# Start-up work of both phases: timeline numbers given names, initial fills cut down and reordered, expert weight loads split over two DMA queues

A Trainium2 kernel in raw Bass, reviewed for correctness before it was run.

## The reference

~~~python
import numpy as np
import jax
import jax.numpy as jnp
def _softmax(x, axis=-1):
    return jax.nn.softmax(x, axis=axis)
def _gelu(x):
    return jax.nn.gelu(x, approximate=True)
def _silu(x):
    return jax.nn.silu(x)
def _sigmoid(x):
    return jax.nn.sigmoid(x)
def _layernorm(x, axis=-1, eps=1e-05):
    m = jnp.mean(x, axis=axis, keepdims=True)
    v = jnp.var(x, axis=axis, keepdims=True)
    return (x - m) / jnp.sqrt(v + eps)
def _scatter_add(tgt, idx, src, axis=0):
    return tgt.at[idx].add(src)
def _segment_sum(src, seg, n):
    return jax.ops.segment_sum(src, seg, n)
kernel_name = 'mk_conv_attn_hybrid_d2_conv_nchw256_r4_55dfe7'
def setup_inputs(seed: int=0):
    np.random.seed(seed)
    _w = jnp.asarray
    def _rec_inputs():
        import jax
        import jax.numpy as jnp
        _gk = jax.random.key(seed)
        x = -0.0002091 + 1 * jax.random.normal(jax.random.fold_in(_gk, 1), (32, 64, 56, 56), jnp.float32)
        return x
    x = _rec_inputs()
    def _L0_conv_setup():
        import jax, jax.numpy as jnp
        import numpy as np
        key = jax.random.key(seed)
        k1, k2 = jax.random.split(key)
        x = jax.random.normal(k1, (32, 64, 56, 56), dtype=jnp.float32)
        fan_in = 64 * 3 * 3
        bound = 1.0 / np.sqrt(fan_in)
        weight = jax.random.uniform(k2, (64, 64, 3, 3), dtype=jnp.float32, minval=-bound, maxval=bound)
        return {'x': x, 'weight': weight}
    _L0_conv_all = _L0_conv_setup()
    _L0_conv_in = {k: v for k, v in _L0_conv_all.items() if k in ('weight',)}
    del _L0_conv_all
    def _L1_attn_setup():
        import jax, jax.numpy as jnp
        import numpy as np
        B, S, D, U = (8, 512, 64, 32)
        key = jax.random.key(seed)
        ks = jax.random.split(key, 5)
        inputs = jax.random.normal(ks[0], (B, S, D), dtype=jnp.float32)
        W_q = jax.random.normal(ks[1], (D, U), dtype=jnp.float32) * (1.0 / np.sqrt(D))
        W_k = jax.random.normal(ks[2], (D, U), dtype=jnp.float32) * (1.0 / np.sqrt(D))
        W_v = jax.random.normal(ks[3], (D, U), dtype=jnp.float32) * (1.0 / np.sqrt(D))
        W_o = jax.random.normal(ks[4], (U, D), dtype=jnp.float32) * (1.0 / np.sqrt(U))
        b_o = jnp.zeros((D,), dtype=jnp.float32)
        return {'inputs': inputs, 'W_q': W_q, 'W_k': W_k, 'W_v': W_v, 'W_o': W_o, 'b_o': b_o}
    _L1_attn_all = _L1_attn_setup()
    _L1_attn_in = {k: v for k, v in _L1_attn_all.items() if k in ('W_q', 'W_k', 'W_v', 'W_o', 'b_o')}
    del _L1_attn_all
    def _L1_ffn_setup():
        import jax, jax.numpy as jnp
        import numpy as np
        BN_EPS = 0.001
        def _bn(h, g, b, m, v):
            return g * (h - m) * jax.lax.rsqrt(v + BN_EPS) + b
        key = jax.random.key(seed)
        ks = jax.random.split(key, 8)
        B, F, Df = (64, 16, 64)
        E, H, D = (8, 64, 64)
        s1 = 1.0 / np.sqrt(Df)
        s2 = 1.0 / np.sqrt(H)
        return {'x': jax.random.normal(ks[0], (B, F, Df), jnp.float32), 'Wr': jax.random.normal(ks[1], (Df, E), jnp.float32) * s1, 'br': jnp.zeros((E,), jnp.float32), 'W1': jax.random.normal(ks[2], (E, Df, H), jnp.float32) * s1, 'b1': jnp.zeros((E, H), jnp.float32), 'g1': jnp.ones((E, H), jnp.float32), 'be1': jnp.zeros((E, H), jnp.float32), 'm1': jnp.zeros((E, H), jnp.float32), 'v1': jnp.ones((E, H), jnp.float32), 'W2': jax.random.normal(ks[3], (E, H, H), jnp.float32) * s2, 'b2': jnp.zeros((E, H), jnp.float32), 'g2': jnp.ones((E, H), jnp.float32), 'be2': jnp.zeros((E, H), jnp.float32), 'm2': jnp.zeros((E, H), jnp.float32), 'v2': jnp.ones((E, H), jnp.float32), 'Wo': jax.random.normal(ks[4], (E, H, D), jnp.float32) * s2, 'bo': jnp.zeros((E, D), jnp.float32)}
    _L1_ffn_all = _L1_ffn_setup()
    _L1_ffn_in = {k: v for k, v in _L1_ffn_all.items() if k in ('Wr', 'br', 'W1', 'b1', 'g1', 'be1', 'm1', 'v1', 'W2', 'b2', 'g2', 'be2', 'm2', 'v2', 'Wo', 'bo')}
    del _L1_ffn_all
    return {'x': x, 'L0_conv_weight': _L0_conv_in['weight'], 'L1_attn_W_q': _L1_attn_in['W_q'], 'L1_attn_W_k': _L1_attn_in['W_k'], 'L1_attn_W_v': _L1_attn_in['W_v'], 'L1_attn_W_o': _L1_attn_in['W_o'], 'L1_attn_b_o': _L1_attn_in['b_o'], 'L1_ffn_Wr': _L1_ffn_in['Wr'], 'L1_ffn_br': _L1_ffn_in['br'], 'L1_ffn_W1': _L1_ffn_in['W1'], 'L1_ffn_b1': _L1_ffn_in['b1'], 'L1_ffn_g1': _L1_ffn_in['g1'], 'L1_ffn_be1': _L1_ffn_in['be1'], 'L1_ffn_m1': _L1_ffn_in['m1'], 'L1_ffn_v1': _L1_ffn_in['v1'], 'L1_ffn_W2': _L1_ffn_in['W2'], 'L1_ffn_b2': _L1_ffn_in['b2'], 'L1_ffn_g2': _L1_ffn_in['g2'], 'L1_ffn_be2': _L1_ffn_in['be2'], 'L1_ffn_m2': _L1_ffn_in['m2'], 'L1_ffn_v2': _L1_ffn_in['v2'], 'L1_ffn_Wo': _L1_ffn_in['Wo'], 'L1_ffn_bo': _L1_ffn_in['bo']}
def reference(x, L0_conv_weight, L1_attn_W_q, L1_attn_W_k, L1_attn_W_v, L1_attn_W_o, L1_attn_b_o, L1_ffn_Wr, L1_ffn_br, L1_ffn_W1, L1_ffn_b1, L1_ffn_g1, L1_ffn_be1, L1_ffn_m1, L1_ffn_v1, L1_ffn_W2, L1_ffn_b2, L1_ffn_g2, L1_ffn_be2, L1_ffn_m2, L1_ffn_v2, L1_ffn_Wo, L1_ffn_bo):
    import jax
    import jax.numpy as jnp
    def _L0_conv_ref(x, weight):
        import jax, jax.numpy as jnp
        import numpy as np
        bw = jnp.sign(weight)
        out = jax.lax.conv_general_dilated(x, bw, window_strides=(1, 1), padding=((1, 1), (1, 1)), dimension_numbers=('NCHW', 'OIHW', 'NCHW'))
        return out
    def _L1_attn_ref(inputs, W_q, W_k, W_v, W_o, b_o):
        import jax, jax.numpy as jnp
        import numpy as np
        B, S, D, U = (8, 512, 64, 32)
        Q = jnp.einsum('bsd,du->bsu', inputs, W_q)
        K = jnp.einsum('bsd,du->bsu', inputs, W_k)
        V = jnp.einsum('bsd,du->bsu', inputs, W_v)
        scale = 1.0 / jnp.sqrt(jnp.asarray(U, dtype=inputs.dtype))
        attn = jnp.einsum('bqu,bku->bqk', Q, K) * scale
        w = jax.nn.softmax(attn, axis=-1)
        out = jnp.einsum('bqk,bku->bqu', w, V)
        return jnp.einsum('bsu,ud->bsd', out, W_o) + b_o + inputs
    def _L1_ffn_ref(x, Wr, br, W1, b1, g1, be1, m1, v1, W2, b2, g2, be2, m2, v2, Wo, bo):
        import jax, jax.numpy as jnp
        import numpy as np
        BN_EPS = 0.001
        def _bn(h, g, b, m, v):
            return g * (h - m) * jax.lax.rsqrt(v + BN_EPS) + b
        feat = jnp.mean(x, axis=0)
        w = jax.nn.softmax(feat @ Wr + br, axis=-1)
        h = jnp.einsum('bfd,edh->bfeh', x, W1) + b1
        h = jax.nn.relu(_bn(h, g1, be1, m1, v1))
        h = jnp.einsum('bfeh,ehk->bfek', h, W2) + b2
        h = jax.nn.relu(_bn(h, g2, be2, m2, v2))
        y = jnp.einsum('bfeh,ehd->bfed', h, Wo) + bo
        return jnp.einsum('bfed,fe->bfd', y, w)
    def _gn(v, G=32, eps=1e-05):
        B_, C_, H_, W_ = v.shape
        g = v.reshape(B_, G, C_ // G, H_, W_)
        m = jnp.mean(g, axis=(2, 3, 4), keepdims=True)
        s = jnp.var(g, axis=(2, 3, 4), keepdims=True)
        return ((g - m) / jnp.sqrt(s + eps)).reshape(v.shape)
    def _ln_c(v, eps=1e-06):
        m = jnp.mean(v, axis=1, keepdims=True)
        s = jnp.var(v, axis=1, keepdims=True)
        return (v - m) / jnp.sqrt(s + eps)
    def _ln_t(v, eps=1e-05):
        m = jnp.mean(v, axis=-1, keepdims=True)
        s = jnp.var(v, axis=-1, keepdims=True)
        return (v - m) / jnp.sqrt(s + eps)
    def _to_tokens(v):
        B_, C_, H_, W_ = v.shape
        return v.reshape(B_, C_, H_ * W_).transpose(0, 2, 1)
    def _from_tokens(t, like):
        B_, C_, H_, W_ = like.shape
        return t.transpose(0, 2, 1).reshape(B_, C_, H_, W_)
    x = x + _L0_conv_ref(_gn(x), L0_conv_weight)
    t = _to_tokens(x)
    t = t + _L1_attn_ref(_ln_t(t), L1_attn_W_q, L1_attn_W_k, L1_attn_W_v, L1_attn_W_o, L1_attn_b_o)
    t = t + _L1_ffn_ref(_ln_t(t), L1_ffn_Wr, L1_ffn_br, L1_ffn_W1, L1_ffn_b1, L1_ffn_g1, L1_ffn_be1, L1_ffn_m1, L1_ffn_v1, L1_ffn_W2, L1_ffn_b2, L1_ffn_g2, L1_ffn_be2, L1_ffn_m2, L1_ffn_v2, L1_ffn_Wo, L1_ffn_bo)
    x = _from_tokens(t, x)
    return x
_drawn_inputs = setup_inputs
def setup_inputs(seed=0):
    import zlib
    import numpy as np
    out = dict(_drawn_inputs(seed))
    spreads = {'L1_attn_b_o': (0.0, 0.8),
     'L1_ffn_br': (0.0, 0.8),
     'L1_ffn_b1': (0.0, 0.8),
     'L1_ffn_g1': (1.0, 0.6),
     'L1_ffn_be1': (0.0, 0.8),
     'L1_ffn_m1': (0.0, 0.8),
     'L1_ffn_v1': (1.0, 0.6),
     'L1_ffn_b2': (0.0, 2.0),
     'L1_ffn_g2': (1.0, 0.6),
     'L1_ffn_be2': (0.0, 2.0),
     'L1_ffn_m2': (0.0, 2.0),
     'L1_ffn_v2': (1.0, 0.6),
     'L1_ffn_bo': (0.0, 2.0)}
    factors = {'L1_attn_W_q': 8.0,
     'L1_attn_W_k': 8.0,
     'L1_attn_W_v': 8.0,
     'L1_attn_W_o': 8.0,
     'L1_ffn_Wr': 8.0,
     'L1_ffn_W1': 8.0,
     'L1_ffn_W2': 8.0,
     'L1_ffn_Wo': 7.396}
    for name, (base, spread) in spreads.items():
        noise = np.random.default_rng([zlib.crc32(name.encode()), seed]).standard_normal(out[name].shape)
        drawn = base * np.exp(spread * noise) if base else spread * noise
        out[name] = jnp.asarray(drawn.astype(out[name].dtype))
    for name, factor in factors.items():
        out[name] = (out[name] * factor).astype(out[name].dtype)
    return out
~~~

## The kernel before

This version passed the check below.

Parts that the change does not touch are left out, as marked.

~~~python
import numpy as np
import concourse.bass as bass
from concourse import mybir
from contextlib import ExitStack
F32, F32R = mybir.dt.float32, mybir.dt.float32r
ALU, ACT, AX = mybir.AluOpType, mybir.ActivationFunctionType, mybir.AxisListType
P = 128
C = 64
HW = 56
PAIRS = HW // 2
HALF = PAIRS * HW
S = 2 * HALF
U = 32
HID, EXP = 64, 8
EP = EXP // 2
CH = 4
CW = HALF // CH
CP = PAIRS // CH
QC = 8
QW = HALF // QC
KB = -(-S // P)
SP = KB * P
MC = 7
MW = S // MC
KS = 3 * U
MR = 4
NMR = -(-KB // MR)
AHEAD = 5
PADW = HW + 2
RB = -(-HALF // P)
RW = RB * P
SCALE = 1.0 / float(np.sqrt(U))
N_M0 = 4 * CH + AHEAD * MR * MC + AHEAD
N_M = 4 * CH + KB * MC + NMR
STEPS = KB + 1
SLOT = QC * STEPS
DVE_LAG = 0.3
VALUE_AFTER = 3.1
PIECE_STEP = 3
NORM_STEP = 2.5
PROJ_STEP = 2
PROJECT_AT = 4
DIVIDE_STEP = 1.4
CONV_AT, NORMS_AT, STATS_AT = 3, 10, 85
def timeline(lag):
    order = []
    for c in range(QC):
        for k in range(0, KB, 2):
            order.append((c * STEPS + k, "attend", "score", (c, k)))
            if k + 1 < KB:
                order.append((c * STEPS + k + 1, "attend", "score", (c, k + 1)))
            order.append((c * STEPS + k + VALUE_AFTER, "attend", "value", (c, k)))
        end, stage = ((c + 1) * STEPS, "attend") if c + 1 < QC else (0, "norms")
        order.append((end + 1.5, stage, "gather", (c,)))
        order.append((end + PROJECT_AT + lag, stage, "project", (c,)))
        order += [(end + PROJECT_AT + 1 + DIVIDE_STEP * n + lag, stage, "divide", (c, n)) for n in range(4)]
    at = NORMS_AT
    for kind, q in (("mean", 0), ("mean", 1), ("var", 0), ("mean", 2), ("var", 1), ("mean", 3), ("var", 2), ("var", 3)):
        order.append((at + lag, "norms", kind, (q,)))
        if kind == "var":
            order.append((at + 5 + lag, "norms", "hi", (q,)))
        at += NORM_STEP
    order += [(STATS_AT + 2.5 * m, "normalize", "stats", (m,)) for m in range(MC)]
    at = STATS_AT + 2.5 * MC
    order += [(at + 1, "normalize", "moments", ()), (at + 5 + lag, "normalize", "pair", ()), (at + 8 + lag, "normalize", "shift", ())]
    order += [(at + 12 + 4 * r + lag, "normalize", "pad", (r,)) for r in range(CH)]
    at = CONV_AT
    for kind, q in (("conv", 0), ("mean", 0), ("conv", 1), ("var", 0), ("mean", 1), ("conv", 2), ("var", 1), ("mean", 2),
                    ("conv", 3), ("var", 2), ("mean", 3), ("var", 3)):
        order.append((at + lag, "prepare", kind, (q,)))
        if kind == "var":
            order += [(at + 7 + PROJ_STEP * n, "prepare", "proj", (q, n)) for n in range(4)]
        at += PIECE_STEP
    order += [(at + 5 + 3 * n + lag, "prepare", "values", (n,)) for n in range(2)]
    border = at + 12
    ahead = AHEAD * MR
    for b in range(KB):
        start, blocks, places, stage = (border, ahead, SLOT - 6 - border, "prepare") if b < ahead else (0.5, KB - ahead, border - 6, "attend")
        for m in range(MC):
            place = start + (b % ahead * MC + m) * places / (blocks * MC)
            order.append((place, stage, "max", (b, m)))
        if b % MR == MR - 1 or b == KB - 1:
            order.append((place + 1.3, stage, "blockmax", (b // MR,)))
            order.append((place + 2.6, stage, "negate", (b // MR,)))
            order.append((place + 4.2, stage, "row", (b // MR,)))
    return sorted(order, key=lambda entry: entry[0])
def rows_needed(c):
    return -(-(c + 1) * 2 * QW // (P * MR))
class Place:
    def __init__(self, slot, use, after):
        self.slot, self.use, self.after = slot, use, after
    def m(self, n):
        return n if self.slot is None else self.slot.count(N_M, N_M0 + n)
    def bank(self):
        return (self.use + (0 if self.slot is None else self.slot.c * N_M + N_M0)) % 2
class Image:
    def __init__(self, c, t=None):
        self.c, self.t, self.parity = c, t, c % 2
    def count(self, per, n):
        return self.c * per + n if self.t is None else self.t * (2 * per) + (self.c * per + n)
    def number(self):
        return self.c if self.t is None else self.t * 2 + self.c
def wait(engine, semaphore, value):
    if not isinstance(value, int) or value > 0:
        engine.wait_ge(semaphore, value)
def wait_apart(engine, semaphore, value, passed):
    wait(engine, semaphore, value)
    engine.sem_inc(passed, 1)
ACT_LAG = 0.8
def walk(engine, images, lag, step):
    order = timeline(lag)
    def slot(normalize, prepare, attend, norms):
        stages = {"normalize": normalize, "prepare": prepare, "attend": attend, "norms": norms}
        uses, after = {}, {}
# ... lines 115 to 139 left out
def attention_phase(nc, images, x, conv_w, w_q, w_k, w_v, w_o, b_o, ident_in, block_in, pair_in, t2_dram, hi_dram, lo_dram, ident, feat):
# ... lines 141 to 143 left out
    with ctx:
        def sb(name, shape, dt=F32):
            return ctx.enter_context(nc.sbuf_tensor(name, shape, dt))
        def sem(name):
            return ctx.enter_context(nc.semaphore(name))
# ... lines 149 to 179 left out
        pb = [ctx.enter_context(nc.psum_tensor(f"bank{j}", [P, 512], F32)) for j in range(8)]
# ... lines 181 to 203 left out
        with nc.Block() as block1:
            @block1.sync
            def _(sp):
                def load(dst, src):
                    sp.dma_start(dst, src).then_inc(loaded_w, 16)
                sp.dma_start(conv_raw[:], conv_w.rearrange("o i a b -> o i (a b)")).then_inc(conv_loaded, 16)
                load(ident[:], ident_in)
                load(block[:], block_in)
                load(pair[:], pair_in)
                for h in range(2):
# ... lines 214 to 218 left out
                    load(bo_col[rows, :], b_o.rearrange("(c a) -> c a", a=1))
                sp.wait_ge(fills_done, 1)
                load(wo_st[0:U, :], w_o)
                load(wo_st[C:C + U, :], w_o)
                def fetch(image):
                    n = image.number()
                    if image.c or image.t is not None:
                        sp.wait_ge(pad_hi, image.count(CH, 0))
                        sp.wait_ge(pad_lo, image.count(CH, 0))
                        sp.wait_ge(tres_ready, image.count(CH, 0))
                    src = x_flat[bass.ds(n, 1)].rearrange("i c n -> (i c) n")
                    for h in range(2):
                        sp.dma_start(xin[h * C:(h + 1) * C, :], src).then_inc(x_loaded, 16)
                    for h in range(2):
                        sp.dma_start(xpk[h * C:(h + 1) * C, :].rearrange("c (r w) -> c r w", w=HW),
                                     x_rows[bass.ds(n, 1), h].rearrange("i c r w -> (i c) r w")).then_inc(xpk_loaded, 16)
                def store(image):
                    n, par = image.number(), image.parity
                    def to(dram):
                        return dram[bass.ds(n, 1)].rearrange("i a c n -> (i a c) n")
                    sp.wait_ge(t2_ready, image.count(4 * QC, 4 * QC))
                    sp.dma_start(to(t2_dram), t2[:, par, :]).then_inc(t2_stored, 16)
                    sp.wait_ge(hi_ready, image.count(CH, CH))
                    sp.dma_start(to(hi_dram), hi[:].bitcast(F32)).then_inc(hi_stored, 16)
                    sp.wait_ge(lo_ready, image.count(CH, CH))
                    sp.dma_start(to(lo_dram), lo[:].bitcast(F32)).then_inc(lo_stored, 16)
                fetch(Image(0))
                fetch(Image(1))
                fetch(Image(2))
                store(Image(0))
                fetch(Image(3))
                store(Image(1))
                loops = (images - 4) // 2
                with sp.Fori(0, loops) as t:
                    for j in range(2):
                        fetch(Image(4 + j, t))
                        store(Image(2 + j, t))
                store(Image(images - 2))
                store(Image(images - 1))
                sp.wait_ge(t2_stored, 16 * images)
                sp.wait_ge(hi_stored, 16 * images)
                sp.wait_ge(lo_stored, 16 * images)
            @block1.gpsimd
            def _(gp):
                gp.memset(wo_st[:], 0.0).then_inc(fills_done, 1)
                gp.memset(den_st[:], 0.0)
                gp.memset(pad[:].bitcast(F32), 0.0)
                gp.memset(conv_st[:].bitcast(F32), 0.0)
                gp.memset(eps5[:], 1e-5)
                gp.memset(neg_max[:].bitcast(F32), 0.0)
                gp.memset(feat[:], 0.0)
                gp.memset(probs[:], 0.0)
                for j in range(2):
                    gp.memset(qs[j][:].bitcast(F32), 0.0)
                    gp.memset(ks[j][:].bitcast(F32), 0.0)
                    gp.memset(vs[j][:, :, 0:U], 0.0)
                    gp.memset(vs[j][:, :, U + 1:C], 0.0)
                    last = gp.memset(vs[j][:, :, U:U + 1], 1.0)
                last.then_inc(fills_done, 1)
                gp.wait_ge(fills_done, 3)
                def step(stage, kind, im, place, *a):
                    if kind == "pad":
                        r, = a
                        rows = slice(r * HW // CH, (r + 1) * HW // CH)
                        cols = slice(r * S // CH, (r + 1) * S // CH)
                        wait_apart(gp, pad_hi, im.count(CH, r + 1), pool_passed)
                        gp.tensor_scalar(xin[:, cols], xin[:, cols], gs[:, 0:1], gb[:, 0:1], ALU.mult, ALU.add).then_inc(pool_chain, 1)
                        gp.wait_ge(pool_chain, im.count(CH, 1 + r))
                        inner = pad[C:P, 1 + rows.start:1 + rows.stop, 1:1 + HW]
                        gp.tensor_tensor(inner, xin[C:P, cols].rearrange("c (h w) -> c h w", w=HW), inner.bitcast(F32), ALU.subtract).then_inc(pad_lo, 1)
                        gp.wait_ge(pad_lo, im.count(CH, r + 1))
                    elif (stage, kind) == ("prepare", "var"):
                        q, = a
                        gp.wait_ge(rstd_ready, im.count(CH, q + 1))
                        gp.tensor_tensor(piece(xn, q), piece(xn, q), rstd[:, q % 2, :], ALU.mult).then_inc(xn_ready, 1)
                        gp.wait_ge(xn_ready, im.count(CH, q + 1))
                        gp.tensor_tensor(piece(base[:, im.parity, :], q), piece(tres, q), piece(xn, q), ALU.add).then_inc(base_ready, 1)
                    elif (stage, kind) == ("norms", "var"):
                        q, = a
                        gp.wait_ge(rstd2_ready, im.count(CH, q + 1))
                        gp.tensor_tensor(piece(xn2, q), piece(xn2, q), rstd2[:, q % 2, :], ALU.mult).then_inc(xn2_ready, 1)
                        gp.wait_ge(xn2_ready, im.count(CH, q + 1))
                        gp.tensor_tensor(piece(feat, q), piece(feat, q), piece(xn2, q), ALU.add).then_inc(feat_ready, 1)
                        gp.wait_ge(hi_ready, im.count(CH, q + 1))
                        if q == 0:
                            wait(gp, lo_stored, im.count(16, 0))
                        gp.tensor_tensor(piece(lo, q), piece(xn2, q), piece(hi, q).bitcast(F32), ALU.subtract).then_inc(lo_ready, 1)
                walk(gp, images, ACT_LAG, step)
            @block1.vector
            def _(dve):
                v = nc.vector
                dve.wait_ge(fills_done, 2)
                v.memset(den_st[U:U + 1, :], 1.0)
                v.memset(den_st[C + U:C + U + 1, :], 1.0)
                for j in range(2):
                    v.memset(ks[j][KS:KS + 1, 0:S].bitcast(F32), 1.0)
                    last = v.memset(vs[j][C:P, KB - 1, :], 0.0)
                last.then_inc(fills_done, 1)
                dve.wait_ge(conv_loaded, 16)
                by_tap = conv_raw[:].rearrange("o i t -> o t i")
                v.tensor_scalar(conv_neg[:], conv_raw[:], 0.0, None, ALU.is_lt).then_inc(dve_chain, 1)
                v.tensor_scalar(conv_raw[:], conv_raw[:], 0.0, None, ALU.is_gt).then_inc(dve_chain, 1)
                dve.wait_ge(dve_chain, 2)
                for h in range(2):
                    last = v.tensor_tensor(conv_sign[:, :, h, :], by_tap, conv_neg[:].rearrange("o i t -> o t i"), ALU.subtract)
                last.then_inc(signs_ready, 1)
                dve.wait_ge(loaded_w, 16 * (3 + 2 * 10 + 2))
                v.tensor_copy(ident_r[:], ident[:]).then_inc(setup, 1)
                for tap in range(9):
                    dy, dx = tap // 3, tap % 3
                    dve.wait_ge(conv_turned, tap + 1)
                    v.tensor_copy(conv_st[:, dy, dx, 0:C], m_bank[tap % 2][:, 0:C])
                    v.tensor_copy(conv_st[:, dy + 1, dx, C:P], m_bank[tap % 2][:, 0:C]).then_inc(weights_ready, 1)
                def step(stage, kind, im, place, *a):
                    par = im.parity
                    if kind == "max":
                        b, m = a
                        dve.wait_ge(m_done, place.m(place.use + 1))
                        v.tensor_reduce(part_max[:, b, m:m + 1], m_bank[place.bank()][:, 0:MW], AX.X, ALU.max).then_inc(m_used, 1)
                    elif kind == "blockmax":
                        r, = a
                        blocks = slice(r * MR, min((r + 1) * MR, KB))
                        dve.wait_ge(m_used, place.m(place.after))
                        v.tensor_reduce(block_max[:, blocks], part_max[:, blocks, :], AX.X, ALU.max).then_inc(negmax_ready, 1)
                    elif kind == "negate":
                        r, = a
                        blocks = slice(r * MR, min((r + 1) * MR, KB))
                        dve.wait_ge(negmax_ready, im.count(2 * NMR, 2 * r + 1))
                        v.tensor_scalar(neg_max[:, KS + blocks.start:KS + blocks.stop], block_max[:, blocks], -1.0, None, ALU.mult).then_inc(negmax_ready, 1)
                    elif kind == "row":
                        r, = a
                        n0, n1 = r * MR * P, min((r + 1) * MR * P, S)
                        dve.wait_ge(m_done, place.m(place.use + 1))
                        v.tensor_copy(qs[par][KS:KS + 1, n0:n1], m_bank[place.bank()][KS:KS + 1, 0:n1 - n0]).then_inc(m_used, 1)
                    elif stage == "normalize":
                        if kind == "stats":
                            m, = a
                            if m == 0:
                                dve.wait_ge(x_loaded, im.count(32, 32))
                            v.bn_stats(stats[:, m, :], xin[:, m * MW:(m + 1) * MW]).then_inc(dve_chain, 1)
                        elif kind == "moments":
                            wait_apart(dve, dve_chain, im.count(MC + 4, 2 + MC), dve_passed)
                            v.bn_aggr(mv[:], stats[:]).then_inc(dve_chain, 1)
                            dve.wait_ge(dve_chain, im.count(MC + 4, 2 + MC + 1))
                            v.tensor_copy(mv2[:, 0:1], mv[:, 0:1])
                            v.scalar_tensor_tensor(mv2[:, 1:2], mv[:, 0:1], mv[:, 0:1], mv[:, 1:2], ALU.mult, ALU.add).then_inc(moments_ready, 1)
                        elif kind == "pair":
                            dve.wait_ge(pair_done, im.count(1, 1))
                            v.tensor_copy(gm[:], x0[:, 0:2]).then_inc(dve_chain, 1)
                            dve.wait_ge(dve_chain, im.count(MC + 4, 2 + MC + 2))
                            v.tensor_tensor(gsq[:, 0:1], gm[:, 0:1], gm[:, 0:1], ALU.mult).then_inc(dve_chain, 1)
                            dve.wait_ge(dve_chain, im.count(MC + 4, 2 + MC + 3))
                            v.tensor_tensor(gvar[:, 0:1], gm[:, 1:2], gsq[:, 0:1], ALU.subtract).then_inc(gvar_ready, 1)
                        elif kind == "shift":
                            dve.wait_ge(gs_ready, im.count(1, 1))
                            v.tensor_scalar(gsq[:, 1:2], gm[:, 0:1], -1.0, None, ALU.mult).then_inc(dve_chain, 1)
                            dve.wait_ge(dve_chain, im.count(MC + 4, 2 + MC + 4))
                            v.tensor_tensor(gb[:, 0:1], gsq[:, 1:2], gs[:, 0:1], ALU.mult).then_inc(gb_ready, 1)
                    elif stage == "prepare":
# ... lines 378 to 387 left out
                        elif kind == "proj":
# ... lines 389 to 394 left out
                            dve.wait_ge(part_hi, im.count(4 * CH, 4 * q + n + 1))
                            v.tensor_tensor(dst, src, dst.bitcast(F32), ALU.subtract).then_inc(m_used, 1)
                    elif kind == "project":
                        c, = a
# ... lines 399 to 401 left out
                    elif kind == "divide":
# ... lines 403 to 411 left out
                        else:
                            v.scalar_tensor_tensor(t2[:, par, cols], onorm[:], bo_col[:, 0:1], base[:, par, cols], ALU.add, ALU.add).then_inc(t2_ready, 1)
                    elif stage == "norms" and kind == "mean":
                        q, = a
# ... lines 416 to 421 left out
            def _(act):
                s = nc.scalar
                act.preload_act_table_set("natural_log_exp_and_others")
                act.wait_ge(fills_done, 3)
                def step(stage, kind, im, place, *a):
                    par = im.parity
                    if stage == "normalize":
# ... lines 429 to 442 left out
                    elif stage == "prepare":
# ... lines 444 to 453 left out
                        elif kind == "proj":
                            q, n = a
                            src = m_bank[place.bank()][0:KS, 0:CW]
                            if n < 2:
                                src = src.rearrange("p (c i) -> p c i", i=QW)
                            act.wait_ge(m_done, place.m(place.use + 1))
                            s.activation(proj_cols((qs, ks)[n // 2][par], slice(0, KS), q, n), src, ACT.Copy).then_inc(part_hi, 1)
                        elif kind == "values":
                            n, = a
# ... lines 463 to 468 left out
                    elif kind == "score":
                        c, k = a
                        n = c * KB + k
                        act.wait_ge(s_done, im.count(QC * KB, n + 1))
                        s.activation(probs[:, n % 4, :], s_bank[n % 3][:, 0:2 * QW], ACT.Exp, scale=SCALE).then_inc(p_ready, 1)
                    elif kind == "gather":
                        c, = a
# ... lines 476 to 494 left out
            def _(pe):
# ... lines 496 to 498 left out
                for tap in range(9):
                    if tap >= 2:
                        pe.wait_ge(weights_ready, tap - 1)
                    mm(m_bank[tap % 2][:, 0:C], conv_sign[:, tap, :, :].rearrange("o h i -> o (h i)"), ident[0:C, 0:C], start=True, stop=True).then_inc(conv_turned, 1)
                pe.wait_ge(weights_ready, 9)
                pe.wait_ge(setup, 1)
                def step(stage, kind, im, place, *a):
                    par = im.parity
                    if kind == "max":
                        b, m = a
                        if (b, m) == (0, 0):
                            pe.wait_ge(m_used, place.m(place.use))
                        wait(pe, m_used, place.m(place.use - 1))
                        mm(m_bank[place.bank()][:, 0:MW], qs[par][0:KS, b * P:(b + 1) * P], ks[par][0:KS, m * MW:(m + 1) * MW], start=True, stop=True).then_inc(m_done, 1)
                    elif kind == "row":
                        r, = a
                        pe.wait_ge(negmax_ready, im.count(2 * NMR, 2 * r + 2))
                        wait(pe, m_used, place.m(place.use - 1))
                        for b in range(r * MR, min((r + 1) * MR, KB)):
                            last = mm(m_bank[place.bank()][0:KS + 1, b % MR * P:(b % MR + 1) * P], neg_max[:, b:b + KS + 1], ident_r[:], start=True, stop=True)
                        last.then_inc(m_done, 1)
                    elif kind == "score":
                        c, k = a
                        if k == 0:
                            wait(pe, m_used, place.m(place.after))
                        if k % 2 and k >= 3:
                            pe.wait_ge(p_ready, im.count(QC * KB, c * KB + k - 2))
                        mm(s_bank[(c * KB + k) % 3][:, 0:2 * QW], ks[par][0:KS + 1, k * P:(k + 1) * P], qs[par][0:KS + 1, c * 2 * QW:(c + 1) * 2 * QW],
                           start=True, stop=True).then_inc(s_done, 1)
                    elif kind == "value":
                        c, k = a
                        if k == 0:
                            wait(pe, o_saved, im.count(QC, c))
                        pe.wait_ge(p_ready, im.count(QC * KB, c * KB + min(k + 2, KB)))
                        for h in range(2):
                            half = slice(h * C, (h + 1) * C)
# ... lines 535 to 551 left out
                    elif stage == "norms" and kind != "divide":
                        q, = a
                        if kind == "mean":
# ... lines 555 to 558 left out
                            else:
                                pe.wait_ge(rln2_ready, im.count(CH, q - 1))
                            mm(x1[:, 0:CW], block[:], piece(t2[:, par, :], q), start=True, stop=True).then_inc(mean2_done, 1)
                        elif kind == "var":
                            if q < 3:
# ... lines 564 to 566 left out
                            pe.wait_ge(sq2_ready, im.count(CH, q + 1))
                            mm(x1[:, 0:CW], block[:], sq2[:, q % 2, :], start=True, stop=True).then_inc(var2_done, 1)
                    elif kind == "pair":
                        pe.wait_ge(moments_ready, im.count(1, 1))
                        wait(pe, v_ready, im.count(2, 0))
                        mm(x0[:, 0:2], pair[:], mv2[:], start=True, stop=True).then_inc(pair_done, 1)
                    elif kind == "conv":
                        q, = a
# ... lines 575 to 585 left out
                    elif kind == "mean":
                        q, = a
                        pe.wait_ge(tres_ready, im.count(CH, q + 1))
                        if q:
                            pe.wait_ge(rln_ready, im.count(CH, q))
                        mm(x0[:, 0:CW], block[:], piece(tres, q), start=True, stop=True).then_inc(mean_done, 1)
                    elif kind == "var":
                        q, = a
# ... lines 594 to 597 left out
                        pe.wait_ge(sq_ready, im.count(CH, q + 1))
                        mm(x0[:, 0:CW], block[:], sq[:, q % 2, :], start=True, stop=True).then_inc(var_done, 1)
                    elif kind == "proj":
                        q, n = a
                        if n == 0:
                            pe.wait_ge(xn_ready, im.count(CH, q + 1))
                        wait(pe, m_used, place.m(place.use - 1))
                        h, weights = n % 2, (wq_st, wk_st)[n // 2]
                        rows = slice(h * C, (h + 1) * C)
                        mm(m_bank[place.bank()][:, 0:CW], weights[rows].rearrange("p r u -> p (r u)"), xn[rows, q * CW:(q + 1) * CW], start=True, stop=True).then_inc(m_done, 1)
                    elif kind == "values":
                        n, = a
# ... lines 610 to 624 left out
                walk(pe, images, 0.0, step)
def rows_of(w):
    return w.rearrange("(e a) h k -> a h e k", a=2)
def expert_phase(nc, images, w_r, b_r, w1, b1, g1, be1, m1, v1, w2, b2, g2, be2, m2, v2, w3, b3, select_in,
# ... lines 629 to 632 left out
    with ctx:
        def sb(name, shape, dt=F32):
            return ctx.enter_context(nc.sbuf_tensor(name, shape, dt))
        def sem(name):
            return ctx.enter_context(nc.semaphore(name))
# ... lines 638 to 649 left out
        NB = 2 * RB
        logits, shifted, powers, gates = (sb(n, [P, NB, EXP]) for n in ("logits", "shifted", "powers", "gates"))
        top, total, inverse = sb("top", [P, NB]), sb("total", [P, NB]), sb("inverse", [P, NB])
        gates_t = sb("gates_t", [EXP, 2 * RW])
        gate_w = sb("gate_w", [P, EP, CW])
        bias_w = sb("bias_w", [P, CW])
        xs = sb("xs", [P, 4, CW], F32R)
        res = sb("res", [P, 2, CW])
        h1, h2 = sb("h1", [P, 2, 2, CW]), sb("h2", [P, 2, 2, CW])
        fin = sb("fin", [P, 2, CW])
        pb = [ctx.enter_context(nc.psum_tensor(f"ebank{j}", [P, 2, 512], F32)) for j in range(4)]
        bank1, bank2, bank3, bank4 = pb
        b_bank = (bank2, bank4)
        loaded, filled, cols_ready, row_ready, chain, w_ready = (sem(n) for n in ("loaded2", "filled2", "cols_ready", "rows_ready2", "chain2", "w_ready2"))
        c2_ready, b3_done, logits_done, shift_ready, powers_ready, gates_ready, turned, turn_saved = (
            sem(n) for n in ("c2_ready", "b3_done", "logits_done", "shift_ready", "powers_ready", "gates_ready", "turned", "turn_saved"))
        half_done = sem("half_done")
        gate_done, gate_saved, gate_passed = sem("gate_done"), sem("gate_saved"), sem("gate_passed")
        xs_loaded, res_loaded = ([sem(f"{n}{p}") for p in range(2)] for n in ("xs_loaded", "res_loaded"))
        a_done, c_done, res_ready, fin_ready, stored = ([sem(f"{n}{p}") for p in range(2)] for n in ("a_done", "c_done", "res_ready", "fin_ready", "stored"))
        a_half, h1_ready, b_done, h2_ready = (
            sem(n) for n in ("a_half", "h1_ready", "b_done", "h2_ready"))
        TURN_BANKS = -(-NB // 4)
        with nc.Block() as block2:
            @block2.sync
            def _(sp):
                def load(dst, src):
                    sp.dma_start(dst, src).then_inc(loaded, 16)
                load(select[:], select_in)
                for h in range(2):
                    load(w1f[h * C:(h + 1) * C, :].rearrange("d (e h) -> d e h", h=HID), w1.rearrange("e d h -> d e h"))
                    load(wr_sb[h * C:(h + 1) * C, :], w_r)
                    load(w3f[h * C:(h + 1) * C, :, :], rows_of(w3)[h])
                    for name, src in (("b1", b1), ("g1", g1), ("be1", be1), ("m1", m1), ("v1", v1), ("b2", b2), ("g2", g2), ("be2", be2), ("m2", m2), ("v2", v2)):
                        sp.dma_start(cols[name][h * C:(h + 1) * C, :], src.rearrange("(e a) h -> a h e", a=2)[h], allow_slow_non_contiguous=True).then_inc(loaded, 16)
                load(b3f[:], b3)
                load(br_row[:], b_r.partition_broadcast(P))
                load(g2row[:], g2.rearrange("e k -> (e k)").partition_broadcast(P))
                load(v2row[:], v2.rearrange("e k -> (e k)").partition_broadcast(P))
                sp.wait_ge(filled, 1)
                for h in range(2):
                    load(w2f[h * C:(h + 1) * C, :, h * HID:(h + 1) * HID], rows_of(w2)[h])
            LOADS = 16 * (1 + 2 * 13 + 4 + 2)
            @block2.gpsimd
            def _(gp):
                gp.memset(w2f[:], 0.0).then_inc(filled, 1)
                gp.memset(c2_st[:], 0.0)
                gp.memset(eps3[:], 1e-3).then_inc(filled, 1)
            @block2.scalar
            def _(act):
                s = nc.scalar
                act.preload_act_table_set("natural_log_exp_and_others")
                act.wait_ge(loaded, LOADS)
                act.wait_ge(filled, 2)
                s.activation(tmp["l1"][:], cols["v1"][:], ACT.Ln, bias=eps3[:])
                s.activation(tmp["l2"][:], cols["v2"][:], ACT.Ln, bias=eps3[:])
                s.activation(r2row[:], v2row[:], ACT.Ln, bias=eps3[:]).then_inc(row_ready, 1)
                act.wait_ge(row_ready, 1)
                s.activation(tmp["r1"][:], tmp["l1"][:], ACT.Exp, scale=-0.5)
                s.activation(tmp["r2"][:], tmp["l2"][:], ACT.Exp, scale=-0.5)
                s.activation(s2row[:], r2row[:], ACT.Exp, scale=-0.5).then_inc(row_ready, 1)
                act.wait_ge(shift_ready, 1)
                s.activation(powers[:], shifted[:], ACT.Exp).then_inc(powers_ready, 1)
            @block2.vector
            def _(dve):
                v = nc.vector
                links = [0]
                def link(ins):
                    links[0] += 1
                    ins.then_inc(chain, 1)
                    dve.wait_ge(chain, links[0])
                dve.wait_ge(loaded, LOADS)
                dve.wait_ge(filled, 2)
                link(v.tensor_copy(w1h[:], w1f[:]))
                v.tensor_tensor(w1l[:], w1f[:], w1h[:].bitcast(F32), ALU.subtract)
                dve.wait_ge(row_ready, 2)
                for n in "12":
# ... lines 727 to 794 left out
        with nc.Block() as block3:
            @block3.sync
            def _(sp):
                def body(turn, _):
                    for p in range(2):
                        sp.wait_ge(a_done[p], turn.count(1, 0))
                        for j in (2 * p, 2 * p + 1):
                            sp.dma_start(xs[0:C, j, :].bitcast(F32), part(hi_dram, turn, j)).then_inc(xs_loaded[p], 16)
                            sp.dma_start(xs[C:P, j, :].bitcast(F32), part(lo_dram, turn, j)).then_inc(xs_loaded[p], 16)
                    for p in range(2):
                        sp.wait_ge(fin_ready[p], turn.count(1, 0))
                        for h in range(2):
                            sp.dma_start(res[h * C:(h + 1) * C, p, :], part(t2_dram, turn, 2 * p + h)).then_inc(res_loaded[p], 16)
                turns(sp, None, body)
            @block3.gpsimd
            def _(gp):
                def body(turn, _):
# ... lines 812 to 816 left out
                    for p in range(2):
                        gp.wait_ge(fin_ready[p], turn.count(1, 1))
                        for h in range(2):
                            dst = out_rows[bass.ds(turn.g * 4 + 2 * p + h, 1), bass.ds(turn.half, 1), :, bass.ds(turn.r * CP, CP), :]
                            gp.dma_start(dst.rearrange("i a c r w -> (i a c) r w"), fin[h * C:(h + 1) * C, p, :].rearrange("c (r w) -> c r w", w=HW)).then_inc(stored[p], 16)
                turns(gp, None, body)
                for p in range(2):
                    gp.wait_ge(stored[p], 16 * 2 * 2 * CH * groups)
            @block3.scalar
            def _(act):
                s = nc.scalar
                def prologue(turn):
                    act.wait_ge(fin_ready[1], turn.block_count(groups, 0))
                    act.wait_ge(res_ready[1], turn.block_count(groups, 0))
                    for e in range(EP + 1):
                        act.wait_ge(gate_done, turn.block_count(EP + 1, e + 1))
                        s.activation(gate_w[:, e, :] if e < EP else bias_w[:], bank4[:, e % 2, 0:CW], ACT.Copy).then_inc(gate_saved, 1)
                def body(turn, _):
                    for n in range(2 * EP):
# ... lines 836 to 864 left out
            def _(pe):
                mm = nc.tensor.matmul
                def prologue(turn):
                    for e in range(EP + 1):
                        wait_apart(pe, gate_saved, turn.block_count(EP + 1, max(e - 1, 0)), gate_passed)
                        weights = select[:, e, :] if e < EP else b3w[:].rearrange("e a c -> e (a c)")
                        mm(bank4[:, e % 2, 0:CW], weights, gates_t[:, bass.ds(turn.half * RW + turn.r * CW, CW)], start=True, stop=True).then_inc(gate_done, 1)
                def layer1(turn, n):
                    p, e = n // EP, n % EP
# ... lines 874 to 910 left out
def build(nc, images, x, conv_w, w_q, w_k, w_v, w_o, b_o, w_r, b_r, w1, b1, g1, be1, m1, v1,
          w2, b2, g2, be2, m2, v2, w3, b3, ident_in, block_in, pair_in, select_in, out):
    t2_dram = nc.dram_tensor("t2_dram", (images, 2, C, HALF), F32).ap()
    hi_dram = nc.dram_tensor("hi_dram", (images, 2, C, HALF), F32).ap()
    lo_dram = nc.dram_tensor("lo_dram", (images, 2, C, HALF), F32).ap()
    with nc.sbuf_tensor("ident", [P, P], F32) as ident, nc.sbuf_tensor("feat", [P, RW], F32) as feat:
# ... lines 917 to 919 left out
INPUTS = ["x", "L0_conv_weight", "L1_attn_W_q", "L1_attn_W_k", "L1_attn_W_v", "L1_attn_W_o", "L1_attn_b_o", "L1_ffn_Wr", "L1_ffn_br",
# ... lines 921 to 930 left out
def kernel(**inputs):
# ... lines 932 to 935 left out
    for name, a in [(n, inputs[n]) for n in INPUTS] + list(constants().items()):
        a = np.ascontiguousarray(a)
        arrays[f"in_{name}_dram"] = a
        args.append(nc.dram_tensor(f"in_{name}_dram", a.shape, F32, kind="ExternalInput").ap())
    shape = tuple(inputs["x"].shape)
    out = nc.dram_tensor("out_dram", shape, F32, kind="ExternalOutput").ap()
# ... lines 942 to 945 left out
~~~

## The change

The edit shortens the set-up of the attention and expert phases and leaves the steady state alone. Fills of memory that is always rewritten before use are dropped or cut to the part that stays constant: the border of `pad`, the tail columns `S:SP` of `qs` and `ks`, and the constant columns of `vs`. The VectorE set-up now prepares the convolution signs first and waits for the Pool fills only afterwards. Half of the expert weights are issued from the ScalarE queue, and the timeline's literals become named constants with the same values.

~~~diff
--- before.py
+++ after.py
@@ -38,11 +38,21 @@
 VALUE_AFTER = 3.1
 PIECE_STEP = 3
 NORM_STEP = 2.5
 PROJ_STEP = 2
+PROJ_AFTER = 7
+BLOCKMAX_AFTER = 1.3
+NEGATE_AFTER = 2.6
+ROW_AFTER = 4.2
+BORDER_AFTER = 12
+MAX_START = 0.5
+GATHER_AT = 1.5
+STATS_STEP = 2.5
 PROJECT_AT = 4
 DIVIDE_STEP = 1.4
-CONV_AT, NORMS_AT, STATS_AT = 3, 10, 85
+CONV_AT = 3
+NORMS_AT = 10
+STATS_AT = 85
 def timeline(lag):
     order = []
     for c in range(QC):
         for k in range(0, KB, 2):
@@ -50,40 +60,40 @@
             if k + 1 < KB:
                 order.append((c * STEPS + k + 1, "attend", "score", (c, k + 1)))
             order.append((c * STEPS + k + VALUE_AFTER, "attend", "value", (c, k)))
         end, stage = ((c + 1) * STEPS, "attend") if c + 1 < QC else (0, "norms")
-        order.append((end + 1.5, stage, "gather", (c,)))
+        order.append((end + GATHER_AT, stage, "gather", (c,)))
         order.append((end + PROJECT_AT + lag, stage, "project", (c,)))
         order += [(end + PROJECT_AT + 1 + DIVIDE_STEP * n + lag, stage, "divide", (c, n)) for n in range(4)]
     at = NORMS_AT
     for kind, q in (("mean", 0), ("mean", 1), ("var", 0), ("mean", 2), ("var", 1), ("mean", 3), ("var", 2), ("var", 3)):
         order.append((at + lag, "norms", kind, (q,)))
         if kind == "var":
             order.append((at + 5 + lag, "norms", "hi", (q,)))
         at += NORM_STEP
-    order += [(STATS_AT + 2.5 * m, "normalize", "stats", (m,)) for m in range(MC)]
-    at = STATS_AT + 2.5 * MC
+    order += [(STATS_AT + STATS_STEP * m, "normalize", "stats", (m,)) for m in range(MC)]
+    at = STATS_AT + STATS_STEP * MC
     order += [(at + 1, "normalize", "moments", ()), (at + 5 + lag, "normalize", "pair", ()), (at + 8 + lag, "normalize", "shift", ())]
     order += [(at + 12 + 4 * r + lag, "normalize", "pad", (r,)) for r in range(CH)]
     at = CONV_AT
     for kind, q in (("conv", 0), ("mean", 0), ("conv", 1), ("var", 0), ("mean", 1), ("conv", 2), ("var", 1), ("mean", 2),
                     ("conv", 3), ("var", 2), ("mean", 3), ("var", 3)):
         order.append((at + lag, "prepare", kind, (q,)))
         if kind == "var":
-            order += [(at + 7 + PROJ_STEP * n, "prepare", "proj", (q, n)) for n in range(4)]
+            order += [(at + PROJ_AFTER + PROJ_STEP * n, "prepare", "proj", (q, n)) for n in range(4)]
         at += PIECE_STEP
     order += [(at + 5 + 3 * n + lag, "prepare", "values", (n,)) for n in range(2)]
-    border = at + 12
+    border = at + BORDER_AFTER
     ahead = AHEAD * MR
     for b in range(KB):
-        start, blocks, places, stage = (border, ahead, SLOT - 6 - border, "prepare") if b < ahead else (0.5, KB - ahead, border - 6, "attend")
+        start, blocks, places, stage = (border, ahead, SLOT - 6 - border, "prepare") if b < ahead else (MAX_START, KB - ahead, border - 6, "attend")
         for m in range(MC):
             place = start + (b % ahead * MC + m) * places / (blocks * MC)
             order.append((place, stage, "max", (b, m)))
         if b % MR == MR - 1 or b == KB - 1:
-            order.append((place + 1.3, stage, "blockmax", (b // MR,)))
-            order.append((place + 2.6, stage, "negate", (b // MR,)))
-            order.append((place + 4.2, stage, "row", (b // MR,)))
+            order.append((place + BLOCKMAX_AFTER, stage, "blockmax", (b // MR,)))
+            order.append((place + NEGATE_AFTER, stage, "negate", (b // MR,)))
+            order.append((place + ROW_AFTER, stage, "row", (b // MR,)))
     return sorted(order, key=lambda entry: entry[0])
 def rows_needed(c):
     return -(-(c + 1) * 2 * QW // (P * MR))
 class Place:
@@ -261,18 +271,17 @@
             @block1.gpsimd
             def _(gp):
                 gp.memset(wo_st[:], 0.0).then_inc(fills_done, 1)
                 gp.memset(den_st[:], 0.0)
-                gp.memset(pad[:].bitcast(F32), 0.0)
+                for edge in (pad[:, 0, :], pad[:, HW + 1, :], pad[:, :, 0], pad[:, :, HW + 1]):
+                    gp.memset(edge.bitcast(F32), 0.0)
                 gp.memset(conv_st[:].bitcast(F32), 0.0)
                 gp.memset(eps5[:], 1e-5)
                 gp.memset(neg_max[:].bitcast(F32), 0.0)
                 gp.memset(feat[:], 0.0)
-                gp.memset(probs[:], 0.0)
                 for j in range(2):
-                    gp.memset(qs[j][:].bitcast(F32), 0.0)
-                    gp.memset(ks[j][:].bitcast(F32), 0.0)
-                    gp.memset(vs[j][:, :, 0:U], 0.0)
+                    gp.memset(qs[j][:, S:SP].bitcast(F32), 0.0)
+                    gp.memset(ks[j][:, S:SP].bitcast(F32), 0.0)
                     gp.memset(vs[j][:, :, U + 1:C], 0.0)
                     last = gp.memset(vs[j][:, :, U:U + 1], 1.0)
                 last.then_inc(fills_done, 1)
                 gp.wait_ge(fills_done, 3)
@@ -306,15 +315,8 @@
                 walk(gp, images, ACT_LAG, step)
             @block1.vector
             def _(dve):
                 v = nc.vector
-                dve.wait_ge(fills_done, 2)
-                v.memset(den_st[U:U + 1, :], 1.0)
-                v.memset(den_st[C + U:C + U + 1, :], 1.0)
-                for j in range(2):
-                    v.memset(ks[j][KS:KS + 1, 0:S].bitcast(F32), 1.0)
-                    last = v.memset(vs[j][C:P, KB - 1, :], 0.0)
-                last.then_inc(fills_done, 1)
                 dve.wait_ge(conv_loaded, 16)
                 by_tap = conv_raw[:].rearrange("o i t -> o t i")
                 v.tensor_scalar(conv_neg[:], conv_raw[:], 0.0, None, ALU.is_lt).then_inc(dve_chain, 1)
                 v.tensor_scalar(conv_raw[:], conv_raw[:], 0.0, None, ALU.is_gt).then_inc(dve_chain, 1)
@@ -323,8 +325,15 @@
                     last = v.tensor_tensor(conv_sign[:, :, h, :], by_tap, conv_neg[:].rearrange("o i t -> o t i"), ALU.subtract)
                 last.then_inc(signs_ready, 1)
                 dve.wait_ge(loaded_w, 16 * (3 + 2 * 10 + 2))
                 v.tensor_copy(ident_r[:], ident[:]).then_inc(setup, 1)
+                dve.wait_ge(fills_done, 2)
+                v.memset(den_st[U:U + 1, :], 1.0)
+                v.memset(den_st[C + U:C + U + 1, :], 1.0)
+                for j in range(2):
+                    v.memset(ks[j][KS:KS + 1, 0:S].bitcast(F32), 1.0)
+                    last = v.memset(vs[j][C:P, KB - 1, :], 0.0)
+                last.then_inc(fills_done, 1)
                 for tap in range(9):
                     dy, dx = tap // 3, tap % 3
                     dve.wait_ge(conv_turned, tap + 1)
                     v.tensor_copy(conv_st[:, dy, dx, 0:C], m_bank[tap % 2][:, 0:C])
@@ -669,27 +678,26 @@
         a_done, c_done, res_ready, fin_ready, stored = ([sem(f"{n}{p}") for p in range(2)] for n in ("a_done", "c_done", "res_ready", "fin_ready", "stored"))
         a_half, h1_ready, b_done, h2_ready = (
             sem(n) for n in ("a_half", "h1_ready", "b_done", "h2_ready"))
         TURN_BANKS = -(-NB // 4)
+        def load(queue, dst, src):
+            queue.dma_start(dst, src).then_inc(loaded, 16)
+        def load_half(queue, h):
+            load(queue, w1f[h * C:(h + 1) * C, :].rearrange("d (e h) -> d e h", h=HID), w1.rearrange("e d h -> d e h"))
+            load(queue, wr_sb[h * C:(h + 1) * C, :], w_r)
+            load(queue, w3f[h * C:(h + 1) * C, :, :], rows_of(w3)[h])
+            for name, src in (("b1", b1), ("g1", g1), ("be1", be1), ("m1", m1), ("v1", v1), ("b2", b2), ("g2", g2), ("be2", be2), ("m2", m2), ("v2", v2)):
+                queue.dma_start(cols[name][h * C:(h + 1) * C, :], src.rearrange("(e a) h -> a h e", a=2)[h], allow_slow_non_contiguous=True).then_inc(loaded, 16)
         with nc.Block() as block2:
             @block2.sync
             def _(sp):
-                def load(dst, src):
-                    sp.dma_start(dst, src).then_inc(loaded, 16)
-                load(select[:], select_in)
-                for h in range(2):
-                    load(w1f[h * C:(h + 1) * C, :].rearrange("d (e h) -> d e h", h=HID), w1.rearrange("e d h -> d e h"))
-                    load(wr_sb[h * C:(h + 1) * C, :], w_r)
-                    load(w3f[h * C:(h + 1) * C, :, :], rows_of(w3)[h])
-                    for name, src in (("b1", b1), ("g1", g1), ("be1", be1), ("m1", m1), ("v1", v1), ("b2", b2), ("g2", g2), ("be2", be2), ("m2", m2), ("v2", v2)):
-                        sp.dma_start(cols[name][h * C:(h + 1) * C, :], src.rearrange("(e a) h -> a h e", a=2)[h], allow_slow_non_contiguous=True).then_inc(loaded, 16)
-                load(b3f[:], b3)
-                load(br_row[:], b_r.partition_broadcast(P))
-                load(g2row[:], g2.rearrange("e k -> (e k)").partition_broadcast(P))
-                load(v2row[:], v2.rearrange("e k -> (e k)").partition_broadcast(P))
+                load(sp, select[:], select_in)
+                load_half(sp, 0)
+                load(sp, b3f[:], b3)
+                load(sp, br_row[:], b_r.partition_broadcast(P))
                 sp.wait_ge(filled, 1)
                 for h in range(2):
-                    load(w2f[h * C:(h + 1) * C, :, h * HID:(h + 1) * HID], rows_of(w2)[h])
+                    load(sp, w2f[h * C:(h + 1) * C, :, h * HID:(h + 1) * HID], rows_of(w2)[h])
             LOADS = 16 * (1 + 2 * 13 + 4 + 2)
             @block2.gpsimd
             def _(gp):
                 gp.memset(w2f[:], 0.0).then_inc(filled, 1)
@@ -697,8 +705,11 @@
                 gp.memset(eps3[:], 1e-3).then_inc(filled, 1)
             @block2.scalar
             def _(act):
                 s = nc.scalar
+                load_half(act, 1)
+                load(act, g2row[:], g2.rearrange("e k -> (e k)").partition_broadcast(P))
+                load(act, v2row[:], v2.rearrange("e k -> (e k)").partition_broadcast(P))
                 act.preload_act_table_set("natural_log_exp_and_others")
                 act.wait_ge(loaded, LOADS)
                 act.wait_ge(filled, 2)
                 s.activation(tmp["l1"][:], cols["v1"][:], ACT.Ln, bias=eps3[:])
~~~

## The check

The check is the build for the chip, then a run in the instruction-level simulator with its race detector on. The run must end, and the outputs must be finite and agree with the reference within bounds. The ways it can end:

A. it passes
B. a data race: two accesses to the same memory (SBUF, PSUM or DRAM) that nothing orders, a PSUM bank conflict among them
C. a semaphore race: a wait that different increments can meet, or an increment or clear that is not ordered with a wait and can change what the wait sees
D. deadlock or hang: instructions wait on each other for ever, whether the build finds the cycle, the simulator stops, or the run times out
E. NaN or inf turns up in an output or on the way
F. wrong values: finite, but they differ from the reference by more than the check allows
G. a read of memory that was never written or still holds another tile's data, or an access out of bounds
H. the build refuses the kernel: no space, an operand or instruction that the hardware rules do not allow, or a check of the builder such as low-precision accumulation
I. the chip stops the program with an error

## The review, before the run

**Timeline.** Each new constant equals the literal it replaces (7, 1.3, 2.6, 4.2, 12, 0.5, 1.5, 2.5). The sort keys and their ties are unchanged, so every `Place` count and bank parity is unchanged.

**`pad`.** Only rows 0 and 57 and columns 0 and 57 are zeroed now. The interior is rows 1..56 by columns 1..56. Pool computes the low part with `inner.bitcast(F32)` as an input on `C:P`, so ScalarE must already have written the high part on those partitions. The convolution reads four row offsets at stride two. Its last row is 42 + 3 + 12 = 57 and its last column is 57, both inside the frame. The frame is never written again, so it holds for every image.

The four edge memsets overlap at the corners: `pad[:, 0, :]` and `pad[:, :, 0]` both write element (0,0). These are two zero writes from one engine to the same partitions with no wait between them. The old code kept its `vs` fills disjoint, so this is new.

The existing code already relies on one engine finishing in order: the `den_st` memsets carry no increment and `last.then_inc(fills_done, 1)` stands for them. A write after a write in that order should therefore count as ordered. This is the place that deserves the least trust.

**`qs`, `ks`.**
- ScalarE writes rows `0:KS` through `proj_cols`, and 4 chunks × 2 halves × 392 = 3136 = `S` columns.
- Row 96 of `qs` comes from the `row` steps. The last copies 3072..3135, and `rows_needed(7)` = 7 = `NMR`.
- Row 96 of `ks` over `0:S` is the VectorE memset of 1.0.
- Block 24 of `max` and `score` reads up to column 3200, and `S:SP` is still zeroed on all rows.

**`vs`.** The last block has 3136 − 3072 = 64 real keys, and `vs[j][C:P, KB - 1, :]` is zeroed in full by VectorE. Every other key has a 1.0 in column `U`. Each therefore already needed a real value in `0:U`, or the earlier version's softmax would have been wrong. The dropped fill of `0:U` was redundant, although the copy itself is not shown.

**`probs`.** `s.activation(probs[:, n % 4, :], s_bank[n % 3][:, 0:2 * QW]...)` writes all 128 partitions and all 392 columns of a slot. `value` waits on `p_ready` for `min(k + 2, KB)`, so no slot is read before it is written.

**VectorE reorder.** `setup` now rises before the fills. PE also waits `weights_ready` at 9, and those tap copies follow the VectorE memsets and the `fills_done` 2 wait. This orders `ks`, `vs`, `den_st` and Pool's `conv_st` fill before PE's step walk. Pool and ScalarE still wait `fills_done` at 3.

There is no cycle. VectorE's `loaded_w` wait needs the `wo_st` loads, which need only Pool's first memset. The sign computation and `ident_r` use nothing that Pool fills.

**Expert loads.** Sync issues 1 + 13 + 2 + 2 = 18 and ScalarE issues 13 + 2 = 15. The sum is 33, and `LOADS` is 16 × (1 + 26 + 4 + 2) = 528 = 16 × 33. Both visible waits ask for the full total, so no subset of completions from the two queues can satisfy them early.

ScalarE issues its DMAs before its own wait, so it cannot block itself. The destinations are disjoint. The loads are plain copies without a cast, which the Trainium skill's page "DMA: Bandwidth & Descriptors" allows from the ScalarE queue. `w2f` still loads behind `filled`.

**Build.** `pad[:, :, 0].bitcast(F32)` has an element step of 58. The dtypes have equal size, so the bitcast should only relabel the pattern. Freed SBUF allows no new conflict, because both queues start after the same block boundary.

**Numerics.** No arithmetic changes.

Chances: A 68%, B 16%, C 3%, D 2%, E 3%, F 2%, G 3%, H 3%, I 0%.

Forecast: A.

## The result

The version failed with a data race.

~~~text
RaceCondition: Single-core race (core 0)
WRITE(pad) without proper synchronization with prior op WRITE(pad) which is Pool instruction #7, but this WRITE is only synchronized with Pool instructions through #4.
Prior Instruction I-216 :  PL Memset out=[dt.float32@pad_set:[[3364, 128], [1, 58]]] mode=Const constant=0 
Current Instruction I-218 :  PL Memset out=[dt.float32@pad_set:[[3364, 128], [58, 58]]] mode=Const constant=0 
~~~

## The repair

A later version passed the same check. Against the failing version:

~~~diff
--- before.py
+++ after.py
@@ -266,19 +266,19 @@
                 store(Image(images - 2))
                 store(Image(images - 1))
                 sp.wait_ge(t2_stored, 16 * images)
                 sp.wait_ge(hi_stored, 16 * images)
                 sp.wait_ge(lo_stored, 16 * images)
             @block1.gpsimd
             def _(gp):
                 gp.memset(wo_st[:], 0.0).then_inc(fills_done, 1)
                 gp.memset(den_st[:], 0.0)
-                for edge in (pad[:, 0, :], pad[:, HW + 1, :], pad[:, :, 0], pad[:, :, HW + 1]):
+                for edge in (pad[:, 0, :], pad[:, HW + 1, :], pad[:, 1:HW + 1, 0], pad[:, 1:HW + 1, HW + 1]):
                     gp.memset(edge.bitcast(F32), 0.0)
                 gp.memset(conv_st[:].bitcast(F32), 0.0)
                 gp.memset(eps5[:], 1e-5)
                 gp.memset(neg_max[:].bitcast(F32), 0.0)
                 gp.memset(feat[:], 0.0)
                 for j in range(2):
                     gp.memset(qs[j][:, S:SP].bitcast(F32), 0.0)
                     gp.memset(ks[j][:, S:SP].bitcast(F32), 0.0)
                     gp.memset(vs[j][:, :, U + 1:C], 0.0)
~~~

## Why

**The fault.** The earlier version cleared `pad` with one instruction, `gp.memset(pad[:].bitcast(F32), 0.0)`. The change replaces it with four:

`for edge in (pad[:, 0, :], pad[:, HW + 1, :], pad[:, :, 0], pad[:, :, HW + 1]):`

`pad` is 58 by 58 elements per partition, since `PADW = HW + 2` = 58, and 58 × 58 = 3364 is the partition step in the message. Each of the two rows covers all 58 columns, and each of the two columns covers all 58 rows. Every row therefore meets every column at one corner, so (0,0), (57,0), (0,57) and (57,57) are each written twice.

**How the message comes about.** The pattern `[[3364, 128], [1, 58]]` is a whole row, and `[[3364, 128], [58, 58]]` is a whole column. I-216 and I-218 are two numbers apart. With four consecutive fills in the printed order, that fits row 0 against column 0, which share (0,0). It would also fit row 57 against column 57. The first reading is the likelier, because column 0 is the first fill in code order to touch an already written element.

None of the four memsets carries a `then_inc`, and Pool executes no wait among them. The first Pool wait in this block is `gp.wait_ge(fills_done, 3)`, after all the fills. Nothing the detector counts therefore places the first corner write before the second.

The message says the later write is synchronized only through Pool instruction #4, while the earlier write is #7. If those numbers run consecutively and the first reading holds, `wo_st` is #5, `den_st` is #6 and row 0 is #7. #4 would then be the last instruction before this block's fills. That fits the absence of any wait, but the numbering itself is not shown.

**The repair.** The two columns become `pad[:, 1:HW + 1, 0]` and `pad[:, 1:HW + 1, HW + 1]`, which are rows 1..56 only. The rows now own the corners. Without double counting, 2 × 58 + 2 × 56 = 228 elements are written, which is 3364 − 56 × 56, the complete frame. No element is written by two of the fills, so there is no pair left to order. This removes the overlap itself and does not merely quiet the detector. The contents of `pad` are the same as intended before.

An increment on each row fill with a Pool wait before the columns should also order the pair. That form is not run.

**What has nothing to do with it.** The named timeline constants, the reduced `qs`, `ks`, `vs` and `probs` fills, the moved VectorE set-up and the split expert loads all stand unchanged in the version that passed. Cutting the `pad` fill down to its frame is also sound, since the repair keeps it.

**What is not settled.** The message names only one pair. That the other corners would have been reported in turn follows from the same geometry, but no run shows it.

## On a chip

Probably only the checker objects: both writes are `constant=0`, so either order leaves zero in the corner. The Trainium skill's page "GPSIMD Engine Reference" adds that each Pool core serves its own 16 partitions and starts the next instruction after finishing its share of the current one, so the two writes to a given partition come from the same core. No chip run is shown.

## The review in hindsight

The review found the exact place. It wrote that the four memsets "overlap at the corners", named (0,0), saw that there is "no wait between them", and called it the place that deserves the least trust. It then gave B 16% and chose A.

The step that went wrong is: "A write after a write in that order should therefore count as ordered." It rested on the `den_st` memsets, which carry no increment and are covered by `last.then_inc(fills_done, 1)`. That pattern shows that another engine, waiting on a later increment, sees the earlier fills as done. It says nothing of two writes on one engine with no wait at all. The conclusion was carried from one case to the other without a line that showed it.

The code offered better evidence. Printed places where a later instruction reads what the same engine wrote have a wait: `gp.wait_ge(pool_chain, im.count(CH, 1 + r))`, `gp.wait_ge(xn_ready, im.count(CH, q + 1))`, and the `link` helper in the expert phase. The old `vs` fills were cut into disjoint column ranges, as the review itself noted before setting it aside.

Nothing shown contradicts the other findings: the later version passed with all of those parts unchanged, including the 33-load count and the moved fills.

## What to carry to other kernels

When one fill is split into several, write out the index ranges and check that they are disjoint, corners included. In this run the race detector reported two Pool writes to the same bytes with no wait between them, although both write the same constant. An increment on a later instruction that covers earlier ones for a waiting engine is not evidence that those instructions are ordered among themselves. Shrinking the two column ranges so that each byte of the frame is written by one fill removed this race without any semaphore.
